# Choosing per query tile and head group which attention units compute their softmax denominators in the first score pass

A Trainium2 kernel in Tile, reviewed for correctness before it was run.

## The reference

~~~python
import numpy as np
import jax
import jax.numpy as jnp
def _softmax(x, axis=-1):
    return jax.nn.softmax(x, axis=axis)
def _gelu(x):
    return jax.nn.gelu(x, approximate=True)
def _silu(x):
    return jax.nn.silu(x)
def _sigmoid(x):
    return jax.nn.sigmoid(x)
def _layernorm(x, axis=-1, eps=1e-05):
    m = jnp.mean(x, axis=axis, keepdims=True)
    v = jnp.var(x, axis=axis, keepdims=True)
    return (x - m) / jnp.sqrt(v + eps)
def _scatter_add(tgt, idx, src, axis=0):
    return tgt.at[idx].add(src)
def _segment_sum(src, seg, n):
    return jax.ops.segment_sum(src, seg, n)
kernel_name = 'mk_macaron_d1_jaxref_r4_6a38c8'
def setup_inputs(seed: int=0):
    np.random.seed(seed)
    _w = jnp.asarray
    def _L0_attn_setup():
        import math
        import jax, jax.numpy as jnp
        import numpy as np
        D_MODEL = 1024
        N_HEADS = 32
        N_KV_HEADS = 8
        D_HEAD = D_MODEL // N_HEADS
        GROUP = N_HEADS // N_KV_HEADS
        ROPE = dict(rope_theta=500000.0, factor=32.0, hi_freq_factor=4.0, lo_freq_factor=1.0, original_context_length=2048)
        def _rope_cos_sin(head_dim, pos, dtype):
            idx = jnp.arange(0, head_dim, 2, dtype=jnp.float32) / head_dim
            freq = 1.0 / (2.0 * math.pi) * ROPE['rope_theta'] ** (-idx)
            factor, lo, hi = (ROPE['factor'], ROPE['lo_freq_factor'], ROPE['hi_freq_factor'])
            L0 = ROPE['original_context_length']
            freq_low, freq_high = (lo / L0, hi / L0)
            freq_scaled = jnp.where(freq < freq_low, freq / factor, freq)
            smooth = jnp.clip((L0 * freq - lo) / (hi - lo), 0.0, 1.0)
            freq_smooth = (1.0 - smooth) * (freq / factor) + smooth * freq
            is_mid = (freq >= freq_low) & (freq <= freq_high)
            freq = jnp.where(is_mid, freq_smooth, freq_scaled)
            phase = 2.0 * math.pi * pos.astype(jnp.float32)[:, None] * freq[None, :]
            emb = jnp.concatenate([phase, phase], axis=-1)
            return (jnp.cos(emb).astype(dtype), jnp.sin(emb).astype(dtype))
        def _rotate_half(x):
            h = x.shape[-1] // 2
            return jnp.concatenate([-x[..., h:], x[..., :h]], axis=-1)
        key = jax.random.key(seed)
        ks = jax.random.split(key, 5)
        B, T = (1, 512)
        s = 0.02
        return {'resid': jax.random.normal(ks[0], (B, T, D_MODEL), jnp.float32), 'Wq': jax.random.normal(ks[1], (D_MODEL, D_MODEL), jnp.float32) * s, 'Wk': jax.random.normal(ks[2], (D_MODEL, N_KV_HEADS * D_HEAD), jnp.float32) * s, 'Wv': jax.random.normal(ks[3], (D_MODEL, N_KV_HEADS * D_HEAD), jnp.float32) * s, 'Wo': jax.random.normal(ks[4], (D_MODEL, D_MODEL), jnp.float32) * s}
    _L0_attn_in = _L0_attn_setup()
    def _L0_ffn_setup():
        import jax, jax.numpy as jnp
        import numpy as np
        B, S, D_IN, D_OUT = (2, 512, 1024, 1024)
        E, K, R = (8, 2, 16)
        SCALING = 32.0 / 16.0
        key = jax.random.key(seed)
        ks = jax.random.split(key, 6)
        x = jax.random.normal(ks[0], (B, S, D_IN), dtype=jnp.float32)
        gate_w = jax.random.normal(ks[1], (E, D_IN), dtype=jnp.float32) * 0.02
        base_w = jax.random.normal(ks[2], (D_OUT, D_IN), dtype=jnp.float32) * 0.02
        base_b = jax.random.normal(ks[3], (D_OUT,), dtype=jnp.float32) * 0.02
        lora_A = jax.random.normal(ks[4], (E, R, D_IN), dtype=jnp.float32) * 0.02
        lora_B = jax.random.normal(ks[5], (E, D_OUT, R), dtype=jnp.float32) * 0.02
        return {'x': x, 'gate_w': gate_w, 'base_w': base_w, 'base_b': base_b, 'lora_A': lora_A, 'lora_B': lora_B}
    _L0_ffn_in = _L0_ffn_setup()
    _d = {'L0_attn_resid': _L0_attn_in['resid'], 'L0_attn_Wq': _L0_attn_in['Wq'], 'L0_attn_Wk': _L0_attn_in['Wk'], 'L0_attn_Wv': _L0_attn_in['Wv'], 'L0_attn_Wo': _L0_attn_in['Wo'], 'L0_ffn_gate_w': _L0_ffn_in['gate_w'], 'L0_ffn_base_w': _L0_ffn_in['base_w'], 'L0_ffn_base_b': _L0_ffn_in['base_b'], 'L0_ffn_lora_A': _L0_ffn_in['lora_A'], 'L0_ffn_lora_B': _L0_ffn_in['lora_B']}
    _x0 = _d['L0_attn_resid']
    _d['L0_attn_resid'] = jax.random.normal(jax.random.fold_in(jax.random.key(seed), 1), (2, 1024, 1024), dtype=_x0.dtype)
    del _x0
    return _d
def reference(L0_attn_resid, L0_attn_Wq, L0_attn_Wk, L0_attn_Wv, L0_attn_Wo, L0_ffn_gate_w, L0_ffn_base_w, L0_ffn_base_b, L0_ffn_lora_A, L0_ffn_lora_B):
    def _L0_attn_ref(resid, Wq, Wk, Wv, Wo):
        import math
        import jax, jax.numpy as jnp
        import numpy as np
        D_MODEL = 1024
        N_HEADS = 32
        N_KV_HEADS = 8
        D_HEAD = D_MODEL // N_HEADS
        GROUP = N_HEADS // N_KV_HEADS
        ROPE = dict(rope_theta=500000.0, factor=32.0, hi_freq_factor=4.0, lo_freq_factor=1.0, original_context_length=2048)
        def _rope_cos_sin(head_dim, pos, dtype):
            idx = jnp.arange(0, head_dim, 2, dtype=jnp.float32) / head_dim
            freq = 1.0 / (2.0 * math.pi) * ROPE['rope_theta'] ** (-idx)
            factor, lo, hi = (ROPE['factor'], ROPE['lo_freq_factor'], ROPE['hi_freq_factor'])
            L0 = ROPE['original_context_length']
            freq_low, freq_high = (lo / L0, hi / L0)
            freq_scaled = jnp.where(freq < freq_low, freq / factor, freq)
            smooth = jnp.clip((L0 * freq - lo) / (hi - lo), 0.0, 1.0)
            freq_smooth = (1.0 - smooth) * (freq / factor) + smooth * freq
            is_mid = (freq >= freq_low) & (freq <= freq_high)
            freq = jnp.where(is_mid, freq_smooth, freq_scaled)
            phase = 2.0 * math.pi * pos.astype(jnp.float32)[:, None] * freq[None, :]
            emb = jnp.concatenate([phase, phase], axis=-1)
            return (jnp.cos(emb).astype(dtype), jnp.sin(emb).astype(dtype))
        def _rotate_half(x):
            h = x.shape[-1] // 2
            return jnp.concatenate([-x[..., h:], x[..., :h]], axis=-1)
        B, T, _ = resid.shape
        q = (resid @ Wq).reshape(B, T, N_HEADS, D_HEAD).transpose(0, 2, 1, 3)
        k = (resid @ Wk).reshape(B, T, N_KV_HEADS, D_HEAD).transpose(0, 2, 1, 3)
        v = (resid @ Wv).reshape(B, T, N_KV_HEADS, D_HEAD).transpose(0, 2, 1, 3)
        cos, sin = _rope_cos_sin(D_HEAD, jnp.arange(T), resid.dtype)
        cos = cos[None, None]
        sin = sin[None, None]
        q = q * cos + _rotate_half(q) * sin
        k = k * cos + _rotate_half(k) * sin
        qg = q.reshape(B, N_KV_HEADS, GROUP, T, D_HEAD)
        att = jnp.einsum('bhgqd,bhkd->bhgqk', qg.astype(jnp.float32), k.astype(jnp.float32)) / math.sqrt(D_HEAD)
        causal = jnp.tril(jnp.ones((T, T), dtype=bool))
        att = jnp.where(causal[None, None, None], att, -jnp.inf)
        probs = jax.nn.softmax(att, axis=-1).astype(resid.dtype)
        ctx = jnp.einsum('bhgqk,bhkd->bhgqd', probs, v)
        out = ctx.reshape(B, N_HEADS, T, D_HEAD).transpose(0, 2, 1, 3).reshape(B, T, D_MODEL)
        return out @ Wo
    def _L0_ffn_ref(x, gate_w, base_w, base_b, lora_A, lora_B):
        import jax, jax.numpy as jnp
        import numpy as np
        B, S, D_IN, D_OUT = (2, 512, 1024, 1024)
        E, K, R = (8, 2, 16)
        SCALING = 32.0 / 16.0
        gate_logits = jnp.einsum('bsd,ed->bse', x, gate_w)
        weights, selected = jax.lax.top_k(gate_logits, K)
        weights = jax.nn.softmax(weights.astype(jnp.float32), axis=2).astype(x.dtype)
        result = jnp.einsum('bsd,od->bso', x, base_w) + base_b
        w_full = jnp.sum(jax.nn.one_hot(selected, E, dtype=x.dtype) * weights[..., None], axis=2)
        low = jnp.einsum('bsd,erd->ebsr', x, lora_A)
        lora_out = jnp.einsum('ebsr,eor,bse->bso', low, lora_B, w_full)
        result = result + SCALING * lora_out
        return result
    x = L0_attn_resid
    x = x + 0.5 * _L0_ffn_ref(_layernorm(x, axis=-1), L0_ffn_gate_w, L0_ffn_base_w, L0_ffn_base_b, L0_ffn_lora_A, L0_ffn_lora_B)
    x = x + _L0_attn_ref(_layernorm(x, axis=-1), L0_attn_Wq, L0_attn_Wk, L0_attn_Wv, L0_attn_Wo)
    x = x + 0.5 * _L0_ffn_ref(_layernorm(x, axis=-1), L0_ffn_gate_w, L0_ffn_base_w, L0_ffn_base_b, L0_ffn_lora_A, L0_ffn_lora_B)
    return x
_drawn_inputs = setup_inputs
def setup_inputs(seed=0):
    import zlib
    import numpy as np
    out = dict(_drawn_inputs(seed))
    spreads = {}
    factors = {'L0_attn_Wq': 4.614, 'L0_attn_Wk': 4.531, 'L0_ffn_base_b': 3.381}
    for name, (base, spread) in spreads.items():
        noise = np.random.default_rng([zlib.crc32(name.encode()), seed]).standard_normal(out[name].shape)
        drawn = base * np.exp(spread * noise) if base else spread * noise
        out[name] = jnp.asarray(drawn.astype(out[name].dtype))
    for name, factor in factors.items():
        out[name] = (out[name] * factor).astype(out[name].dtype)
    return out
~~~

## The kernel before

This version passed the check below.

~~~python
from collections import deque
from contextlib import ExitStack, nullcontext
import concourse.bass as bass
import concourse.tile as tile
from concourse import bass_isa, mybir
from concourse.masks import make_identity
from concourse._compat import with_exitstack
FP = mybir.dt.float32
FPR = mybir.dt.float32r
HP = mybir.dt.float16
I32 = mybir.dt.int32
AF = mybir.ActivationFunctionType
ALU = mybir.AluOpType
AX = mybir.AxisListType
B, T, D = 2, 1024, 1024
NH, NKV, DH, GRP = 32, 8, 32, 4
E, R = 8, 16
P = 128
KB = D // P
NT = B * T // P
TPB = T // P
EPS = 1e-5
XS = 1024.0
MROW = 32768.0
MLOW = 2048.0
NEG = 57344.0
LATE = TPB
ATT = [t for t in range(NT) if t != LATE] + [LATE]
LOOK = [6, 6, 4, 4, 3, 3, 3, 3]
BATCH = 4
SKEW = 2
AHEAD = 5
NEARLY = 3
NSUM = 2
LNS = 6.931471805599453
SB, LB = 3, 2
@with_exitstack
def kernel_body(
    ctx: ExitStack,
    tc: tile.TileContext,
    x_in: bass.AP,
    wb_in: bass.AP,
    a_in: bass.AP,
    g_in: bass.AP,
    lb_in: bass.AP,
    bias_in: bass.AP,
    wq_in: bass.AP,
    wk_in: bass.AP,
    wv_in: bass.AP,
    wo_in: bass.AP,
    cos_in: bass.AP,
    sin_in: bass.AP,
    out: bass.AP,
):
    nc = tc.nc
    xf = x_in.rearrange("b t d -> (b t) d")
    of = out.rearrange("b t d -> (b t) d")
    const = ctx.enter_context(tc.tile_pool(name="const", bufs=1))
    wres = ctx.enter_context(tc.tile_pool(name="wres", bufs=1))
    small = ctx.enter_context(tc.tile_pool(name="small", bufs=SB))
    xp = ctx.enter_context(tc.tile_pool(name="xp", bufs=5))
    fpool = ctx.enter_context(tc.tile_pool(name="f32", bufs=1))
    hlp = ctx.enter_context(tc.tile_pool(name="hl", bufs=2))
    tp = ctx.enter_context(tc.tile_pool(name="tp", bufs=4))
    dram = ctx.enter_context(tc.tile_pool(name="dram", bufs=1, space=bass.MemoryType.DRAM))
    p_dense = ctx.enter_context(tc.tile_pool(name="p_dense", bufs=2, space=bass.MemoryType.PSUM))
    p_misc = ctx.enter_context(tc.tile_pool(name="p_misc", bufs=1, space=bass.MemoryType.PSUM))
    rp = ctx.enter_context(tc.tile_pool(name="rp", bufs=1))
    stat = ctx.enter_context(tc.tile_pool(name="stat", bufs=1))
    p_s1 = ctx.enter_context(tc.tile_pool(name="p_s1", bufs=2, space=bass.MemoryType.PSUM))
    p_s2 = ctx.enter_context(tc.tile_pool(name="p_s2", bufs=2, space=bass.MemoryType.PSUM))
    p_av = ctx.enter_context(tc.tile_pool(name="p_av", bufs=1, space=bass.MemoryType.PSUM))
    rcp = ctx.enter_context(tc.tile_pool(name="rch", bufs=12))
    vp = ctx.enter_context(tc.tile_pool(name="va", bufs=TPB + 1))
    ident = const.tile([P, P], FP)
    make_identity(nc, ident)
    negid = const.tile([P, P], HP)
    nc.gpsimd.tensor_scalar(negid, ident, NEG, 0.0, ALU.mult, ALU.add)
    cmask = const.tile([P, P], HP)
    nc.gpsimd.memset(cmask, 0.0)
    nc.gpsimd.affine_select(
        out=cmask, in_=cmask, compare_op=ALU.is_ge, fill=-NEG, base=0,
        pattern=[[-1, P]], channel_multiplier=1,
    )
    tri = const.tile([P, E, E], FP)
    nc.gpsimd.memset(tri, 1.0)
    nc.gpsimd.affine_select(
        out=tri, in_=tri, compare_op=ALU.is_gt, fill=0.0, base=0,
        pattern=[[1, E], [-1, E]], channel_multiplier=0,
    )
    mhalf = const.tile([P, 1], FP)
    nc.gpsimd.memset(mhalf, -0.5)
    half = const.tile([P, 1], FP)
    nc.gpsimd.memset(half, 0.5)
    ones = const.tile([P, DH], FP)
    nc.gpsimd.memset(ones, 2.0**-10)
    identh = const.tile([P, P], HP)
    nc.gpsimd.tensor_scalar(identh, ident, 1.0, 0.0, ALU.mult, ALU.add)
    cosT = const.tile([P, TPB, DH // 2], FP)
    sinT = const.tile([P, TPB, DH], FP)
    bb = const.tile([P, D], FP)
    qst = [stat.tile([P, NH, P], HP, name=f"qst{j}") for j in range(2)]
    kst = stat.tile([P, NKV, P], HP)
    kts = stat.tile([P, TPB + 1, NKV, P], HP)
    wss = [stat.tile([P, 2, KB // 2, 512], HP, name=f"ws{j}") for j in range(3)]
    nc.gpsimd.memset(kst[:, :, 3 * DH : 3 * DH + 1], -MROW)
    nc.gpsimd.memset(kst[:, :, 3 * DH + 1 : 3 * DH + 2], -MROW / MLOW)
    nc.gpsimd.memset(kst[:, :, 3 * DH + 2 :], 0.0)
    xts, Ts = {}, {}
    pinned = [True]
    def pin(ins):
        if pinned[0]:
            tc.keep_in_program_order(ins)
    late = {}
    def load_x(t):
        xt = xp.tile([P, D], FP, name="xt")
        pin(nc.sync.dma_start(out=xt, in_=late["x"] if t == LATE and late else xf[bass.ts(t, P), :]))
        xts[t] = xt
    load_x(0)
    wb = wres.tile([P, 2, 2, KB, 512], HP)
    ag = wres.tile([P, 2, KB, P + E], HP)
    lbh = wres.tile([P, D], FPR)
    lbl = wres.tile([P, D], FPR)
    wstr = dram.tile([5, 2, P, 2, KB // 2, 512], HP)
    HK = KB // 2
    S, INV = {}, {}
    stream = deque()
    stage_ctx = ExitStack()
    stg = stage_ctx.enter_context(tc.tile_pool(name="stg", bufs=1))
    def piece(slot, srcs, h, eng):
        if slot < 0:
            st = wss[slot].rearrange("p a k n -> p (a k n)").bitcast(FP)
            st = st.rearrange("p (k n) -> p k n", n=512)
        elif slot >= 3:
            st = (qst + [kts[:, HK : 2 * HK]])[slot - 3]
            st = st.rearrange("p k h c -> p (k h c)" if slot == 5 else "p h c -> p (h c)")
            st = st.bitcast(FP).rearrange("p (k n) -> p k n", n=512)
        else:
            st = stg.tile([P, HK, 512], FP, name=f"st{slot}")
        c = 0
        for src in srcs:
            n = src.shape[1]
            ins = eng.dma_start(
                out=st[:, :, c : c + n],
                in_=src[h * (D // 2) : (h + 1) * (D // 2), :].rearrange("(k p) n -> p k n", p=P),
            )
            pin(ins)
            c += n
        return st
    def pow2(aps, junk, name):
        am = small.tile([P, 2], FP, name="am")
        for j, (ap, jk) in enumerate(zip(aps, junk)):
            nc.scalar.activation(jk, ap, AF.Square, accum_out=am[:, j : j + 1])
        sq = small.tile([P, 1], FP, name="sq")
        nc.gpsimd.tensor_tensor(sq, am[:, 0:1], am[:, 1:2], ALU.add)
        ar = small.tile([P, 1], FP, name="ar")
        nc.gpsimd.partition_all_reduce(ar, sq, P, bass_isa.ReduceOp.max)
        nc.gpsimd.tensor_scalar(ar, ar, 2.0**-120, 2.0**120, ALU.max, ALU.min)
        nc.gpsimd.tensor_tensor(ar, ar, half, ALU.pow)
        e = small.tile([P, 1], FP, name="e")
        nc.vector.tensor_scalar(e.bitcast(I32), ar.bitcast(I32), 0x7F800000, None, ALU.bitwise_and)
        tag = "_".join(map(str, name))
        s = const.tile([P, 1], FP, name="s_" + tag)
        nc.vector.reciprocal(s, e)
        nc.vector.tensor_scalar(s, s, 16384.0, None, ALU.mult)
        inv = const.tile([P, 1], FP, name="i_" + tag)
        nc.gpsimd.tensor_scalar(inv, e, 1.0 / 16384.0, 0.0, ALU.mult, ALU.add)
        S[name], INV[name] = s, inv
    marks = {}
    def mark(name):
        return tc.issue_after(marks[name].ins) if name else nullcontext()
    def split(hi, lo, src, s, k, after=(None, None)):
        if k % 4 == 3:
            nc.gpsimd.tensor_scalar(hi, src, s, 0.0, ALU.mult, ALU.add)
        else:
            with mark(after[0]):
                nc.scalar.activation(hi, src, AF.Copy, scale=s)
        with mark(after[1]):
            nc.vector.scalar_tensor_tensor(lo, src, s, hi, ALU.mult, ALU.subtract)
    def prep_base(n, sts):
        pow2(sts, [wb[:, n, 0, h * HK : (h + 1) * HK, :] for h in range(2)], ("b", n))
        for k in range(KB):
            after = (None, None)
            if n == 0 and k > 0:
                after = ("xn", "nb") if k == 1 else ("hi", "lo")
            split(wb[:, n, 0, k, :], wb[:, n, 1, k, :], sts[k // HK][:, k % HK, :], S["b", n], k, after)
        u = const.tile([P, 1], FP, name=f"uf{n}")
        nc.gpsimd.tensor_scalar(u, INV["b", n], 0.5 / XS, 0.0, ALU.mult, ALU.add)
        S["uf", n] = u
    def prep_gate(sts):
        pow2(sts, [ag[:, 0, h * HK : (h + 1) * HK, :] for h in range(2)], ("a",))
        for h in range(2):
            k = slice(h * HK, (h + 1) * HK)
            split(ag[:, 0, k], ag[:, 1, k], sts[h], S["a",], 0)
        cg = const.tile([P, 1], FP)
        nc.gpsimd.tensor_scalar(cg, INV["a",], 1.0 / XS, 0.0, ALU.mult, ALU.add)
        inva2 = const.tile([P, 1], FP)
        nc.gpsimd.tensor_scalar(inva2, INV["a",], 2.0, 0.0, ALU.mult, ALU.add)
        S["cg"], S["inva2"] = cg, inva2
    def prep_lora(st):
        for n in range(2):
            c = bass.ts(n, 512)
            nc.scalar.activation(lbh[:, c], st[:, c], AF.Copy, scale=S["b", n])
            nc.vector.scalar_tensor_tensor(
                lbl[:, c], st[:, c], S["b", n], lbh[:, c].bitcast(FP), ALU.mult, ALU.subtract
            )
        nc.scalar.mul(bb, bb, 0.5)
    KV = [wk_in, wv_in]
    CHUNKS = {
        2: (KV, [(("k",), 0, 256), (("v",), 256, 512)]),
        0: ([wq_in[:, 0:512]], [(("q", 0), 0, 512)]),
        1: ([wq_in[:, 512:1024]], [(("q", 1), 0, 512)]),
        3: ([wo_in[:, 0:512]], [(("o", 0), 0, 512)]),
        4: ([wo_in[:, 512:1024]], [(("o", 1), 0, 512)]),
    }
    staged, written = {}, set()
    def stage(ci, h, slot, eng):
        staged[ci, h] = piece(slot, CHUNKS[ci][0], h, eng)
    kth = kts[:, 0:HK].rearrange("p k h c -> p (k h c)")
    kth = kth.rearrange("p (a k n) -> p a k n", a=2, n=512)
    def prep_stream(ci, slots, after, keep):
        parts = CHUNKS[ci][1]
        sts = [staged.pop((ci, h)) for h in range(2)]
        sps = []
        for h in range(2):
            sps.append(wss[slots[h]] if slots[h] < 3 else kth)
            if h == 0:
                for name, c0, c1 in parts:
                    pow2([st[:, :, c0:c1] for st in sts], [sps[0][:, j, :, c0:c1] for j in range(2)], name)
                    yield
            sp = sps[h]
            for k in range(HK):
                for name, c0, c1 in parts:
                    split(sp[:, 0, k, c0:c1], sp[:, 1, k, c0:c1], sts[h][:, k, c0:c1], S[name], k)
                yield
            nc.scalar.dma_start(out=wstr[ci, h], in_=sp)
            if keep:
                stream.append((ci, sp))
            if after[h]:
                stage(*after[h], nc.sync)
            yield True
    def prep_rest():
        yield from prep_stream(2, (0, 1), [(1, 0, 0), (1, 1, 1)], True)
        yield from prep_stream(3, (2, 3), [(4, 0, 2), (4, 1, 5)], False)
        yield from prep_stream(0, (2, 0), [None, None], True)
        for j in range(2):
            nc.gpsimd.memset(qst[j][:, :, 3 * DH :], 0.0)
        yield from prep_stream(1, (1, 2), [None, None], True)
        yield from prep_stream(4, (0, 1), [None, None], False)
    def scales():
        for n in range(2):
            c = const.tile([P, 1], FP, name=f"cs{n}")
            nc.vector.scalar_tensor_tensor(
                c, INV["q", n], 2.0**26 / (DH**0.5), INV["k",], ALU.mult, ALU.mult
            )
            S["cs", n] = c
            m = const.tile([P, 1], FP, name=f"ncs{n}")
            nc.gpsimd.tensor_scalar(m, c, -1.0, 0.0, ALU.mult, ALU.add)
            S["ncs", n] = m
            u = const.tile([P, 1], FP, name=f"uo{n}")
            nc.vector.scalar_tensor_tensor(
                u, INV["v",], 1024.0, INV["o", n], ALU.mult, ALU.mult
            )
            S["uo", n] = u
    class Split:
        def __init__(self, n):
            self.hl = hlp.tile([P, 2 * D], HP, name="hl")
            self.tt = tp.tile([P, 2 * KB, P], HP, name="tt")
            self.n, self.done = n, 0
        def add(self, src, act=False):
            w, i = D // self.n, self.done
            src = src[:, i * w : (i + 1) * w]
            hi = self.hl[:, 2 * i * w : (2 * i + 1) * w]
            if act:
                marks["hi"] = nc.scalar.copy(hi, src)
            else:
                nc.gpsimd.tensor_scalar(hi, src, 1.0, 0.0, ALU.mult, ALU.add)
            marks["lo"] = nc.vector.tensor_tensor(self.hl[:, (2 * i + 1) * w : (2 * i + 2) * w], src, hi, ALU.subtract)
            m = 2 * KB // self.n
            pin(
                nc.sync.dma_start_transpose(
                    out=self.tt[:, i * m : (i + 1) * m, :], in_=self.hl[:, 2 * i * w : (2 * i + 2) * w]
                )
            )
            self.done += 1
        def high(self, k):
            m = KB // self.n
            return self.tt[:, k // m * 2 * m + k % m, :]
        def low(self, k):
            m = KB // self.n
            return self.tt[:, k // m * 2 * m + m + k % m, :]
    def layernorm(xt, act=False, n=1):
        st = small.tile([P, 2, 6], FP, name="bst")
        for c in range(2):
            nc.vector.bn_stats(st[:, c, :], xt[:, bass.ts(c, 512)])
        mv = small.tile([P, 2], FP, name="mv")
        nc.vector.bn_aggr(mv, st.rearrange("p a b -> p (a b)"))
        ve = small.tile([P, 1], FP, name="ve")
        nc.gpsimd.tensor_scalar(ve, mv[:, 1:2], EPS, None, ALU.add)
        r = small.tile([P, 1], FP, name="r")
        nc.gpsimd.tensor_tensor(r, ve, mhalf, ALU.pow)
        n1 = small.tile([P, 1], FP, name="n1")
        nc.vector.scalar_tensor_tensor(n1, ve, r, r, ALU.mult, ALU.mult)
        nc.vector.tensor_scalar(n1, n1, -0.5 * XS, 1.5 * XS, ALU.mult, ALU.add)
        rs = small.tile([P, 1], FP, name="rs")
        nc.vector.tensor_tensor(rs, n1, r, ALU.mult)
        nb = small.tile([P, 1], FP, name="nb")
        marks["nb"] = nc.vector.scalar_tensor_tensor(nb, mv[:, 0:1], -1.0, rs, ALU.mult, ALU.mult)
        xn = fpool.tile([P, D], FP, name="xn")
        sp = Split(n)
        for i in range(n):
            c = bass.ts(i, D // n)
            marks["xn"] = nc.scalar.activation(xn[:, c], xt[:, c], AF.Identity, bias=nb, scale=rs)
            sp.add(xn, act)
        return sp
    def dense(ps, tt, wsel, n=512, last=True):
        for k in range(KB):
            wh, wl = wsel(k)
            th, tl = tt.high(k), tt.low(k)
            nc.tensor.matmul(ps, lhsT=th, rhs=wh, start=(k == 0), stop=False)
            nc.tensor.matmul(ps, lhsT=th, rhs=wl, start=False, stop=False)
            nc.tensor.matmul(ps, lhsT=tl, rhs=wh, start=False, stop=(last and k == KB - 1))
            if k % 2 == 1:
                yield
    turn = [2]
    def prefetch(ci):
        for h in range(2):
            w = wss[turn[0] % 3]
            turn[0] += 1
            nc.sync.dma_start(out=w, in_=wstr[ci, h])
            stream.append((ci, w))
    order = deque()
    def dense_streamed(ps, tt, ci):
        halves = []
        for h in range(2):
            c, w = stream.popleft()
            assert c == ci
            halves.append(w)
        def wsel(k):
            w = halves[k // (KB // 2)]
            return w[:, 0, k % (KB // 2), :], w[:, 1, k % (KB // 2), :]
        yield from dense(ps, tt, wsel)
        if order:
            prefetch(order.popleft())
    def ffn(xt, tt, done):
        psa = p_misc.tile([P, 512], FP, name="misc")
        yield from dense(psa[:, 0 : P + E], tt, lambda k: (ag[:, 0, k, :], ag[:, 1, k, :]))
        nc.gpsimd.tensor_tensor(xt, xt, bb, ALU.add)
        lg = small.tile([P, E], FP, name="lg")
        nc.scalar.activation(lg, psa[:, P : P + E], AF.Copy, scale=S["cg"])
        nv = small.tile([P, 1], FP, name="nv")
        nc.vector.tensor_reduce(nv, lg, AX.X, ALU.max, negate=True)
        ex = small.tile([P, E], FP, name="ex")
        nc.scalar.activation(ex, lg, AF.Exp, bias=nv)
        fe = lg.unsqueeze(1).to_broadcast([P, E, E])
        ee = lg.unsqueeze(2).to_broadcast([P, E, E])
        lw = small.tile([P, E, R], FP, name="lw", bufs=1)
        gt, eq = lw[:, :, 0:E], lw[:, :, E : 2 * E]
        nc.vector.tensor_tensor(gt, fe, ee, ALU.is_gt)
        nc.vector.tensor_tensor(eq, fe, ee, ALU.is_equal)
        nc.vector.tensor_tensor(eq, eq, tri, ALU.mult)
        nc.vector.tensor_tensor(gt, gt, eq, ALU.add)
        rk = small.tile([P, E], FP, name="rk")
        nc.vector.tensor_reduce(rk, gt, AX.X, ALU.add)
        nc.vector.scalar_tensor_tensor(ex, rk, 1.5, ex, ALU.is_lt, ALU.mult)
        sm = small.tile([P, 1], FP, name="sm")
        nc.vector.tensor_reduce(sm, ex, AX.X, ALU.add)
        nc.vector.reciprocal(sm, sm)
        nc.vector.tensor_scalar(ex, ex, sm, S["inva2"], ALU.mult, ALU.mult)
        nc.vector.tensor_tensor(
            lw, psa[:, 0:P].rearrange("p (e r) -> p e r", r=R),
            ex.unsqueeze(2).to_broadcast([P, E, R]), ALU.mult,
        )
        yield True
        psb = [None, None]
        lh = ll = None
        for n in range(2):
            ps = p_dense.tile([P, 512], FP, name="pd")
            psb[n] = ps
            yield from dense(
                ps, tt, lambda k: (wb[:, n, 0, k, :], wb[:, n, 1, k, :]), last=False
            )
            if n == 0:
                pst = p_misc.tile([P, 512], FP, name="misc")
                nc.tensor.transpose(pst[:, 0:P], lw.rearrange("p e r -> p (e r)"), ident)
                lh = small.tile([P, P], FPR, name="lh", bufs=LB)
                ll = small.tile([P, P], FPR, name="ll", bufs=LB)
                nc.scalar.copy(lh, pst[:, 0:P])
                nc.vector.tensor_tensor(ll, pst[:, 0:P], lh.bitcast(FP), ALU.subtract)
                yield
            c = bass.ts(n, 512)
            nc.tensor.matmul(ps, lhsT=lh, rhs=lbh[:, c], start=False, stop=False)
            nc.tensor.matmul(ps, lhsT=lh, rhs=lbl[:, c], start=False, stop=False)
            nc.tensor.matmul(ps, lhsT=ll, rhs=lbh[:, c], start=False, stop=True)
            nc.vector.scalar_tensor_tensor(xt[:, c], ps, S["uf", n], xt[:, c], ALU.mult, ALU.add)
            done(n)
            if n == 0:
                yield True
    def stage_a1(t):
        tt = layernorm(xts[t], t < 2)
        yield
        def done(n):
            if n == 1:
                Ts["x2", t] = layernorm(xts[t])
                if t == LATE:
                    late["x"] = dram.tile([P, D], FP, name="xlate")
                    nc.sync.dma_start(out=late["x"], in_=xts.pop(t))
        yield from ffn(xts[t], tt, done)
        yield True
    def rope(ps, n, nh, i):
        qs = rp.tile([P, 16, DH], FP, name="qs")[:, 0:nh, :]
        nc.scalar.activation(qs, ps.rearrange("p (h d) -> p h d", d=DH), AF.Copy, scale=2.0**-23)
        t1 = rp.tile([P, 16, DH], FP, name="t1")[:, 0:nh, :]
        t2 = rp.tile([P, 16, DH], FP, name="t2")[:, 0:nh, :]
        H = DH // 2
        nc.vector.tensor_tensor(
            t1.rearrange("p h (a d) -> p (h a) d", a=2),
            qs.rearrange("p h (a d) -> p (h a) d", a=2),
            cosT[:, i, :].unsqueeze(1).to_broadcast([P, 2 * nh, H]), ALU.mult,
        )
        nc.gpsimd.tensor_tensor(
            t2[:, :, 0:H], qs[:, :, H:DH],
            sinT[:, i, 0:H].unsqueeze(1).to_broadcast([P, nh, H]), ALU.mult,
        )
        nc.gpsimd.tensor_tensor(
            t2[:, :, H:DH], qs[:, :, 0:H],
            sinT[:, i, H:DH].unsqueeze(1).to_broadcast([P, nh, H]), ALU.mult,
        )
        nc.vector.tensor_tensor(t1, t1, t2, ALU.add)
        return t1
    KT, VA, QS, CTX, CT = {}, {}, {}, {}, {}
    def kv_out(t, ps):
        i = t % TPB
        k1 = rope(ps[:, 0:256], 256, NKV, i)
        va = vp.tile([P, NKV, DH], FP, name="va")
        nc.scalar.activation(
            va, ps[:, 256:512].rearrange("p (g d) -> p g d", d=DH), AF.Copy, scale=2.0**-30
        )
        VA[t] = va
        ks = kst
        nc.scalar.copy(ks[:, :, 0:DH], k1)
        nc.vector.tensor_tensor(ks[:, :, DH : 2 * DH], k1, ks[:, :, 0:DH], ALU.subtract)
        nc.vector.tensor_copy(ks[:, :, 2 * DH : 3 * DH], ks[:, :, 0:DH])
        kt = kts[:, (t + TPB) % (TPB + 1)]
        nc.sync.dma_start_transpose(out=kt, in_=ks.rearrange("p g c -> p (g c)"))
        KT[t] = kt
    def q_out(t, n, ps):
        qs = QS[t] = qst[t % 2]
        q1 = rope(ps, 512, 16, t % TPB)
        h = slice(n * 16, n * 16 + 16)
        nc.scalar.copy(qs[:, h, 0:DH], q1)
        nc.vector.tensor_tensor(qs[:, h, 2 * DH : 3 * DH], q1, qs[:, h, 0:DH], ALU.subtract)
        nc.vector.tensor_copy(qs[:, h, DH : 2 * DH], qs[:, h, 0:DH])
        ready[t] = n + 1
        if t == LATE and n == 1:
            late["q"] = dram.tile([P, NH, P], HP, name="qlate")
            nc.sync.dma_start(out=late["q"], in_=qs)
    def stage_a2(t):
        tt = Ts.pop(("x2", t))
        for ci in (2, 0, 1):
            ps = p_dense.tile([P, 512], FP, name="pd")
            yield from dense_streamed(ps, tt, ci)
            if ci == 2:
                kv_out(t, ps)
            else:
                q_out(t, ci, ps)
            yield True
    def first_a2(ts):
        tts = [Ts.pop(("x2", t)) for t in ts]
        for ci in (2, 0, 1):
            pss = [p_dense.tile([P, 512], FP, name="pd") for t in ts]
            for h in range(2):
                c, w = stream.popleft()
                assert c == ci
                for tt, ps in zip(tts, pss):
                    for k in range(HK):
                        kk = h * HK + k
                        th, tl = tt.high(kk), tt.low(kk)
                        nc.tensor.matmul(ps, lhsT=th, rhs=w[:, 0, k, :], start=(kk == 0), stop=False)
                        nc.tensor.matmul(ps, lhsT=th, rhs=w[:, 1, k, :], start=False, stop=False)
                        nc.tensor.matmul(ps, lhsT=tl, rhs=w[:, 0, k, :], start=False, stop=(kk == KB - 1))
                yield
            for t, ps in zip(ts, pss):
                if ci == 2:
                    kv_out(t, ps)
                else:
                    q_out(t, ci, ps)
    def qt_load(t, g):
        q = qtp.tile([P, GRP, P], HP, name="qt")
        nc.sync.dma_start_transpose(
            out=q, in_=QS[t][:, g * GRP : (g + 1) * GRP, :].rearrange("p h c -> p (h c)")
        )
        return q
    def ring(t):
        return (t + TPB) % (TPB + 1)
    RC = {}
    def unit_s1(t, g):
        b0 = t - t % TPB
        L = t - b0 + 1
        q = Ts.pop(("q1", (t, g)))
        own = L > NSUM
        cs, ncs = S["cs", g // 4], S["ncs", g // 4]
        mx = small.tile([P, 2, GRP], FP, name="mx")
        nb = small.tile([P, 2, GRP], FP, name="nbx")
        su = small.tile([P, 2, GRP], FP, name="su")
        parts = 1 if L <= 4 else 2
        for c in range(parts):
            j0, n = 4 * c, min(4, L - 4 * c)
            nh = max(1, 4 // n)
            for h0 in range(0, GRP, nh):
                ps = p_s1.tile([P, 512], FP, name="s1")
                pv = ps[:, 0 : nh * n * P].rearrange("p (h k) -> p h k", h=nh)
                diag = j0 + n == L
                for h in range(nh):
                    j = 0
                    while j < n:
                        r, k = ring(b0 + j0 + j), 1
                        while j + k < n and ring(b0 + j0 + j + k) == r + k:
                            k += 1
                        nc.tensor.matmul(
                            pv[:, h, j * P : (j + k) * P], lhsT=q[0 : 3 * DH, h0 + h, :],
                            rhs=kts[0 : 3 * DH, r : r + k, g, :],
                            start=(h == 0 and j == 0), stop=(not diag and h == nh - 1 and j + k == n),
                            skip_group_check=True,
                        )
                        j += k
                if diag:
                    nc.tensor.matmul(
                        pv[:, :, (n - 1) * P :], lhsT=negid,
                        rhs=cmask.unsqueeze(1).to_broadcast([P, nh, P]),
                        start=False, stop=True, skip_group_check=True,
                    )
                hs = slice(h0, h0 + nh)
                nc.vector.tensor_reduce(mx[:, c, hs], pv, AX.X, ALU.max)
                if own:
                    nc.vector.tensor_scalar(nb[:, c, hs], mx[:, c, hs], ncs, -LNS, ALU.mult, ALU.add)
                    for h in range(nh):
                        junk = pp.tile([P, 512], HP, name="junk", bufs=1)
                        nc.scalar.activation(
                            junk[:, 0 : n * P], pv[:, h, :], AF.Exp, bias=nb[:, c, h0 + h : h0 + h + 1],
                            scale=cs, accum_out=su[:, c, h0 + h : h0 + h + 1],
                        )
                yield
        m, s = mx[:, 0, :], su[:, 0, :]
        if parts == 2:
            m = small.tile([P, GRP], FP, name="m4")
            nc.vector.tensor_tensor(m, mx[:, 0, :], mx[:, 1, :], ALU.max)
            nc.vector.tensor_tensor(mx, mx, m.unsqueeze(1).to_broadcast([P, 2, GRP]), ALU.subtract)
            nc.scalar.activation(mx, mx, AF.Exp, scale=cs)
            nc.vector.tensor_tensor(su, su, mx, ALU.mult)
            nc.vector.tensor_tensor(s, s, su[:, 1, :], ALU.add)
        hs = slice(g * GRP, (g + 1) * GRP)
        mh = QS[t][:, hs, 3 * DH]
        ml = QS[t][:, hs, 3 * DH + 1]
        m2 = small.tile([P, GRP], FP, name="m2")
        nc.gpsimd.tensor_scalar(m2, m, MLOW / MROW, 0.0, ALU.mult, ALU.add)
        nc.vector.tensor_scalar(mh, m, 1.0 / MROW, None, ALU.mult)
        nc.vector.scalar_tensor_tensor(ml, mh, -MLOW, m2, ALU.mult, ALU.add)
        Ts["q2", t, g] = qt_load(t, g)
        if own:
            rc = small.tile([P, GRP], FP, name="rc4")
            nc.vector.reciprocal(rc, s)
            rhl = rcp.tile([P, 2, GRP], HP, name="rhl")
            nc.gpsimd.tensor_scalar(rhl[:, 0, :], rc, 1.0, 0.0, ALU.mult, ALU.add)
            nc.gpsimd.tensor_tensor(rhl[:, 1, :], rc, rhl[:, 0, :], ALU.subtract)
            RC[t, g] = rhl
    pend = deque()
    ready = {}
    avt = [None, None]
    class Context:
        def __init__(self):
            self.tt = tp.tile([P, 2 * KB, P], HP, name="tt")
        def high(self, k):
            return self.tt[:, k, :]
        def low(self, k):
            return self.tt[:, KB + k, :]
    def av_batch():
        t, g, L, us = pend.popleft()
        own = L > NSUM
        if us[0][0] == 0:
            avt[0] = p_av.tile([P, 2, P], FP, name="av")
        av = avt[0]
        last = us[-1][0] == L - 1
        first = us[0][0] == 0
        run = []
        for j, p32 in reversed(us):
            for i, w in enumerate((VA[t - t % TPB + j][:, g, :], ones)[: 1 if own else 2]):
                for h in range(GRP):
                    rows = slice(h * DH, (h + 1) * DH)
                    run.append((av[rows, i, :], w, p32[:, h, :], (0, h * DH)))
            if own and first and len(run) == GRP:
                rhl = RC.pop((t, g))
                for i in range(2):
                    for h in range(GRP):
                        rows = slice(h * DH, (h + 1) * DH)
                        run.append((av[rows, 1, :], rhl[:, i, h : h + 1].to_broadcast([P, DH]), identh, (0, h * DH)))
        prev = None
        for n, (o, w, r, pos) in enumerate(run):
            with ExitStack() as st:
                if prev is not None:
                    st.enter_context(tc.high_priority())
                    st.enter_context(tc.issue_after(prev.ins))
                prev = nc.tensor.matmul(
                    o, lhsT=w, rhs=r, start=(first and n < GRP), stop=(last and n == len(run) - 1),
                    skip_group_check=True, tile_position=pos,
                )
        if own and first:
            avt[1] = pp.tile([P, P], FP, name="rt", bufs=2)
            nc.scalar.copy(avt[1], av[:, 1, :])
        if last:
            o2 = pp.tile([P, P], FP, name="o2", bufs=2)
            if own:
                nc.vector.tensor_tensor(o2, av[:, 0, :], avt[1], ALU.mult)
            else:
                o = pp.tile([P, 2, P], FP, name="o", bufs=1)
                nc.scalar.copy(o, av)
                nc.vector.reciprocal(o[:, 1, :], o[:, 1, :])
                nc.vector.tensor_tensor(o2, o[:, 0, :], o[:, 1, :], ALU.mult)
            if t not in CTX:
                CTX[t] = Context()
            c = CTX[t]
            nc.scalar.copy(c.high(g), o2)
            nc.gpsimd.tensor_tensor(c.low(g), o2, c.high(g), ALU.subtract)
            if g == NKV - 1:
                CT[t] = CTX.pop(t)
    def av_add(t, g, j, L, p32):
        if not pend or len(pend[-1][3]) == BATCH or pend[-1][0:2] != (t, g):
            pend.append((t, g, L, []))
        pend[-1][3].append((j, p32))
        after = 0
        while len(pend) > 1:
            after = sum(len(b[3]) for b in list(pend)[1:])
            if after < SKEW:
                break
            av_batch()
    s2_ins = []
    def behind(g, n):
        while True:
            if len(s2_ins) > n:
                with tc.issue_after(s2_ins[-1 - n]):
                    v = next(g, 0)
            else:
                v = next(g, 0)
            if v == 0:
                return
            yield v
    def unit_s2(t, g):
        b0 = t - t % TPB
        L = t - b0 + 1
        q = Ts.pop(("q2", t, g))
        cs = S["cs", g // 4]
        for j in range(L):
            ps = p_s2.tile([P, GRP, P], FP, name="s2")
            ins = nc.tensor.matmul(
                ps.rearrange("p h k -> p (h k)"), lhsT=KT[b0 + j][:, g, :],
                rhs=q.rearrange("p h k -> p (h k)"), start=True, stop=True,
            )
            s2_ins.append(ins.ins)
            p32 = pp.tile([P, GRP, P], FP, name="p32", bufs=8)
            nc.scalar.activation(p32, ps, AF.Exp, scale=cs)
            if j == L - 1:
                nc.gpsimd.affine_select(
                    out=p32, in_=p32, compare_op=ALU.is_ge, fill=0.0, base=0,
                    pattern=[[0, GRP], [1, P]], channel_multiplier=-1,
                )
            av_add(t, g, j, L, p32)
            yield
    def stage_c1(t):
        while t not in CT:
            av_batch()
        tt = CT.pop(t)
        xt = xts[t]
        for n in range(2):
            ps = p_dense.tile([P, 512], FP, name="pd")
            yield from dense_streamed(ps, tt, 3 + n)
            c = bass.ts(n, 512)
            nc.vector.scalar_tensor_tensor(xt[:, c], ps, S["uo", n], xt[:, c], ALU.mult, ALU.add)
            if n == 0:
                yield True
        Ts["x3", t] = layernorm(xt)
        yield True
    def stage_c2(t):
        xt = xts[t]
        def done(n):
            if t == LATE:
                c = bass.ts(n, 512)
                nc.sync.dma_start(out=of[bass.ts(t, P), c], in_=xt[:, c])
            elif n == 1:
                nc.sync.dma_start(out=of[bass.ts(t, P), :], in_=xt)
        yield from ffn(xt, Ts.pop(("x3", t)), done)
        xts.pop(t)
        for u in {LATE - 1: (t + 5, t + 6), NT - 5: (LATE,), LATE: ()}.get(t, (t + 5,)):
            if u < NT:
                load_x(u)
        yield True
    def roundrobin(gens):
        gens = list(gens)
        while gens:
            for g in list(gens):
                try:
                    next(g)
                    yield
                except StopIteration:
                    gens.remove(g)
    agst = wss[0].rearrange("p a k n -> p (a k n)").bitcast(FP)
    agst = agst.rearrange("p (a k n) -> p a k n", a=2, n=256)[:, :, :, 0 : P + E]
    for h in range(2):
        for src, c in ((a_in, slice(0, P)), (g_in, slice(P, P + E))):
            pin(
                nc.sync.dma_start(
                    out=agst[:, h, :, c],
                    in_=src[h * (D // 2) : (h + 1) * (D // 2), :].rearrange("(k p) n -> p k n", p=P),
                )
            )
    gst = [agst[:, h] for h in range(2)]
    b0 = [piece(h - 2, [wb_in[:, 0:512]], h, nc.sync) for h in range(2)]
    load_x(1)
    a1 = [stage_a1(t) for t in range(3)]
    next(a1[0])
    prep_gate(gst)
    b1 = [piece(3 + h, [wb_in[:, 512:1024]], h, nc.sync) for h in range(2)]
    lst = xp.tile([P, D], FP, name="xt")
    pin(nc.sync.dma_start(out=lst, in_=lb_in))
    load_x(2)
    next(a1[1])
    pin(nc.sync.dma_start(out=bb, in_=bias_in.partition_broadcast(P)))
    prep_base(0, b0)
    stage(2, 0, 0, nc.scalar)
    stage(2, 1, 1, nc.scalar)
    prep_base(1, b1)
    prep_lora(lst)
    stage(3, 0, 2, nc.sync)
    stage(3, 1, 5, nc.sync)
    stage(0, 0, 3, nc.sync)
    stage(0, 1, 4, nc.sync)
    next(a1[2])
    pin(nc.sync.dma_start(out=cosT, in_=cos_in.rearrange("(i p) d -> p i d", p=P)))
    pin(nc.sync.dma_start(out=sinT, in_=sin_in.rearrange("(i p) d -> p i d", p=P)))
    load_x(3)
    pinned[0] = False
    pr = prep_rest()
    def chunk(g):
        for end in g:
            yield
            if end:
                return
    START = (0, 0, 1, 1, 0, 1, 2, 2, 2, "f", "f", "f", "f", "f", "f")
    f2 = None
    for t in START:
        if t == "f":
            f2 = f2 or first_a2([0, 1])
            while not stream:
                next(pr)
            next(f2)
            continue
        for _ in chunk(a1[t]):
            if len(stream) < 3:
                next(pr, None)
    for _ in f2:
        pass
    for _ in pr:
        pass
    scales()
    stage_ctx.close()
    qtp = ctx.enter_context(tc.tile_pool(name="qt", bufs=5, reuse_waits="tile"))
    pp = ctx.enter_context(tc.tile_pool(name="pp", bufs=2, reuse_waits="tile"))
    units = [(t, g) for t in ATT for g in range(NKV)]
    gens = {}
    def flush(_):
        while pend:
            av_batch()
        yield True
    STAGES = {"a1": stage_a1, "a2": stage_a2, "c1": stage_c1, "c2": stage_c2, "av": flush}
    SIZE = {"a1": 5.3, "a2": 5, "c1": 5.5, "c2": 5.3, "av": 0}
    def chunks(p):
        for key in p:
            if key not in gens:
                gens[key] = STAGES[key[0]](key[1])
            for end in gens[key]:
                yield
                if end:
                    break
    NORMAL = "c2 c2 c2 a2 c1 a2 a1 c1 a2 a1 a1"
    SEQS = {
        2: "a2 c2 c2 c2 c1 c1 a2 a2",
        LATE: "c2 c2 c2 av a1 a2 a1 c1 a2 c1 a2 a1",
        LATE + 1: "c2 c2 a2 a2 a1 a1 a1 a2 c2",
        LATE + 2: "a2 c1 a2 a1 c1 a2 a1 a1",
        NT - 2: "c2 c2 a2 c1 a2 c1 a2",
        NT - 1: "c2- c2 c1 c2 c1 c2",
    }
    def plan(s):
        if s == 0:
            return [("a1", 3)] * 3 + [("a1", 4)] * 3
        if s == NT:
            return (
                [("c2", NT - 2)] * 2 + [("av", s)] + [("c1", NT - 1)] * 2
                + [("c2", NT - 2)] * 1 + [("c1", LATE)] * 2
                + [("c2", NT - 1)] * 3 + [("c2", LATE)] * 3
            )
        tile = {
            "a2": s + 1 if 2 <= s + 1 < NT else None,
            "a1": s + 2 if 5 <= s + 2 < NT else None,
            "c1": s - 1 if s - 1 != LATE else None,
            "c2": s - 2 if s >= 2 else None,
            "c2-": s - 3,
            "c2+": s - 1,
            "av": s,
        }
        return [(k[:2], tile[k]) for k in SEQS.get(s, NORMAL).split() if tile[k] is not None]
    plans = [plan(s) for s in range(NT + 1)]
    for p in plans:
        left = {}
        for k, t in p:
            if k in ("a2", "c1"):
                order.append(left.setdefault((k, t), [2, 0, 1] if k == "a2" else [3, 4]).pop(0))
    def qt1(u):
        if u < len(units):
            Ts["q1", units[u]] = qt_load(*units[u])
    maxima = [0]
    def look(u):
        while maxima[0] < min(u, len(units)):
            v = maxima[0]
            maxima[0] += 1
            if v + 1 < u or u % (LATE * NKV):
                qt1(v + 1)
            yield from unit_s1(*units[v])
    def step(s):
        p = plans[s]
        for k, t in p:
            if k == "a1" and t in xts and (k, t) not in gens:
                gens[k, t] = stage_a1(t)
                next(gens[k, t])
        npieces = sum(SIZE[k] for k, _ in p)
        dn = behind(chunks(p), 3 * AHEAD if s < NEARLY else AHEAD)
        if s == LATE:
            t = ATT[s]
            while ready.get(t, 0) < 1:
                next(dn)
            u = s * NKV
            qt1(u)
            for _ in look(u + LOOK[t % TPB]):
                next(dn, None)
                next(dn, None)
            for _ in dn:
                pass
            return
        t = s if s < NT else LATE
        pos = ATT.index(t) * NKV
        if s == NT:
            npieces = 8
        nslots = (t % TPB + 1) * NKV
        done = 0
        slot = 0
        for g in range(NKV):
            u = pos + g + 1 + LOOK[t % TPB]
            if s == LATE - 1:
                u = min(u, LATE * NKV)
            if s == NT - 1 and g == 3:
                QS[LATE] = qst[LATE % 2]
                nc.sync.dma_start(out=QS[LATE], in_=late["q"])
            if u < len(units) and units[u][0] != t and s < NT - 1:
                while s != LATE - 1 and ready.get(units[u][0], 0) < (1 if units[u][1] < 4 else 2):
                    next(dn)
                    done += 1
            s1 = look(u)
            for _ in unit_s2(t, g):
                next(s1, None)
                slot += 1
                while done < npieces * slot / nslots:
                    next(dn, None)
                    done += 1
            for _ in s1:
                pass
        for _ in dn:
            pass
    load_x(4)
    prefetch(order.popleft())
    qt1(0)
    for _ in look(LOOK[0]):
        pass
    for s in range(NT + 1):
        step(s)
_OUTS = [((2, 1024, 1024), "float32")]
def _rope_tables():
    import math
    import numpy as np
    f = np.float32
    idx = np.arange(0, DH, 2, dtype=f) / f(DH)
    freq = f(1.0 / (2.0 * math.pi)) * np.power(f(500000.0), -idx, dtype=f)
    factor, lo, hi, l0 = 32.0, 1.0, 4.0, 2048
    scaled = np.where(freq < f(lo / l0), freq / f(factor), freq)
    smooth = np.clip((f(l0) * freq - f(lo)) / f(hi - lo), f(0.0), f(1.0))
    mid = (f(1.0) - smooth) * (freq / f(factor)) + smooth * freq
    freq = np.where((freq >= f(lo / l0)) & (freq <= f(hi / l0)), mid, scaled)
    phase = (f(2.0 * math.pi) * np.arange(T, dtype=f))[:, None] * freq[None, :]
    cos, sin = np.cos(phase), np.sin(phase)
    return (
        np.ascontiguousarray(cos.astype(f)),
        np.ascontiguousarray(np.concatenate([-sin, sin], axis=-1).astype(f)),
    )
def kernel(**inputs):
    import numpy as _np
    import concourse.bacc as _bacc
    import concourse.tile as _tile
    from concourse import mybir as _mybir
    from concourse.bass_utils import run_bass_kernel_spmd as _run
    cos, sin = _rope_tables()
    lay = {
        "x": inputs["L0_attn_resid"],
        "wb": inputs["L0_ffn_base_w"].T,
        "la": inputs["L0_ffn_lora_A"].reshape(E * R, D).T,
        "gw": inputs["L0_ffn_gate_w"].T,
        "lb": inputs["L0_ffn_lora_B"].transpose(0, 2, 1).reshape(E * R, D),
        "bias": inputs["L0_ffn_base_b"],
        "wq": inputs["L0_attn_Wq"],
        "wk": inputs["L0_attn_Wk"],
        "wv": inputs["L0_attn_Wv"],
        "wo": inputs["L0_attn_Wo"],
        "cos": cos,
        "sin": sin,
    }
    nc = _bacc.Bacc("TRN2", target_bir_lowering=False, num_devices=1)
    arrays, args = {}, []
    for name, a in lay.items():
        a = _np.ascontiguousarray(a)
        arrays[f"in_{name}_dram"] = a
        args.append(nc.dram_tensor(f"in_{name}_dram", a.shape, _mybir.dt.from_np(a.dtype), kind="ExternalInput").ap())
    for i, (shape, dtype) in enumerate(_OUTS):
        dt = _mybir.dt.from_np(_np.dtype(dtype))
        args.append(nc.dram_tensor(f"out_{i}_dram", shape, dt, kind="ExternalOutput").ap())
    with _tile.TileContext(nc, schedule_with_timeline_sim=True) as tc:
        kernel_body(tc, *args)
    r = _run(nc, [arrays], core_ids=[0])
    got = tuple(r.results[0][f"out_{i}_dram"] for i in range(len(_OUTS)))
    return got[0]
~~~

## The change

The threshold `NSUM` becomes a table `OWN` of bit masks, indexed by the number of key tiles and by head group. A set bit makes `unit_s1` take the softmax denominator from an extra exponential pass on ScalarE. A clear bit leaves the denominator to TensorE, through the `ones` matmuls in `av_batch`. Long rows then mix the two methods across head groups, which shares the denominator work between ScalarE and TensorE.

~~~diff
--- before.py
+++ after.py
@@ -30,9 +30,9 @@
 BATCH = 4
 SKEW = 2
 AHEAD = 5
 NEARLY = 3
-NSUM = 2
+OWN = [0, 0, 255, 255, 0b01101101, 0b01101101, 0b01010101, 0b01010101]
 LNS = 6.931471805599453
 SB, LB = 3, 2
 @with_exitstack
 def kernel_body(
@@ -497,9 +497,9 @@
     def unit_s1(t, g):
         b0 = t - t % TPB
         L = t - b0 + 1
         q = Ts.pop(("q1", (t, g)))
-        own = L > NSUM
+        own = OWN[L - 1] >> g & 1
         cs, ncs = S["cs", g // 4], S["ncs", g // 4]
         mx = small.tile([P, 2, GRP], FP, name="mx")
         nb = small.tile([P, 2, GRP], FP, name="nbx")
         su = small.tile([P, 2, GRP], FP, name="su")
@@ -575,9 +575,9 @@
         def low(self, k):
             return self.tt[:, KB + k, :]
     def av_batch():
         t, g, L, us = pend.popleft()
-        own = L > NSUM
+        own = OWN[L - 1] >> g & 1
         if us[0][0] == 0:
             avt[0] = p_av.tile([P, 2, P], FP, name="av")
         av = avt[0]
         last = us[-1][0] == L - 1
~~~

## The check

The check is the build for the chip, then a run in the instruction-level simulator with its race detector on. The run must end, and the outputs must be finite and agree with the reference within bounds. The ways it can end:

A. it passes
B. a data race: two accesses to the same memory (SBUF, PSUM or DRAM) that nothing orders, a PSUM bank conflict among them
C. a semaphore race: a wait that different increments can meet, or an increment or clear that is not ordered with a wait and can change what the wait sees
D. deadlock or hang: instructions wait on each other for ever, whether the build finds the cycle, the simulator stops, or the run times out
E. NaN or inf turns up in an output or on the way
F. wrong values: finite, but they differ from the reference by more than the check allows
G. a read of memory that was never written or still holds another tile's data, or an access out of bounds
H. the build refuses the kernel: no space, an operand or instruction that the hardware rules do not allow, or a check of the builder such as low-precision accumulation
I. the chip stops the program with an error

## The review, before the run

**What the table says.** `own = OWN[L - 1] >> g & 1` parses as `(OWN[L-1] >> g) & 1`.
- L = 1, 2 gives 0 for every group, and L = 3, 4 gives 1 for every group, both as before.
- L = 5, 6 uses 0b01101101, so groups 1, 4, 7 are now not own.
- L = 7, 8 uses 0b01010101, so groups 1, 3, 5, 7 are not own.

Per batch element that is 2·3 + 2·4 = 14 units, 28 in all. Each has `own` false and L > 4, a combination the old rule `L > NSUM` could never produce.

**`su` in `unit_s1`: least trust.** `su` is a fresh `small.tile([P, 2, GRP], FP, name="su")` for each unit. Its only initial writer is `accum_out=su[:, c, h0 + h : h0 + h + 1]`, inside `if own:`. `parts = 1 if L <= 4 else 2`, so every new unit has `parts == 2`.

The block `if parts == 2:` does not test `own`. It runs `nc.vector.tensor_tensor(su, su, mx, ALU.mult)` and then `nc.vector.tensor_tensor(s, s, su[:, 1, :], ALU.add)`. Before the change `parts == 2` implied `own`, so both halves of `su` were always filled. Now the multiply is the first access to the tile, and it reads all 8 columns of `su`.

The first case is t = 4, g = 1 (L = 5, mask bit 1 clear). The multiply both reads and writes `su`, so the tile gets its slot at that instruction. No write precedes the read.

The pool has `SB` = 3 slots. Units t = 2 and t = 3 wrote 16 `su` tiles and (4, 0) wrote the 17th, so this 18th tile reuses a slot. The previous holder was an L = 4 unit, which wrote only `su[:, 0, :]`. Column half 0 therefore still holds an earlier tile's sums, and half 1 may never have been written. The simulator refuses such a read. That the result is dropped, since `s` is used only under the later `if own:`, does not help: the instruction is still issued.

**`mx` and `m`.** `tensor_reduce(mx[:, c, hs], ...)` runs for both parts whatever `own` is. The maximum, subtract and Exp are all fed. Safe.

**`nb` and `junk`.** They are written and read only inside `if own:`. Safe.

**`RC` pairing.** `RC[t, g]` is set under `own` in `unit_s1` and popped under `own` in `av_batch`. Both compute it from the same L and g, so there is no missing key or leftover. Fewer `rhl` tiles are live than before, against 12 slots.

**PSUM `av`, not own, several batches.** `BATCH` is 4, so L = 5..8 takes two batches, which is new for this path.
- In the first batch the first four matmuls (i = 0, h = 0..3) have `start=(first and n < GRP)`, one per 32-partition quadrant.
- As the Trainium skill's PSUM page says, a starting matmul clears the written bits of the whole bank on its quadrants, so the i = 1 columns are overwritten on first use and added to afterwards.
- The second batch starts nothing and accumulates both halves. `avt[0]` is replaced only when `us[0][0] == 0`. Safe.

**Finish.** At `last`, a unit that is not own copies both halves to `o`, takes the reciprocal and multiplies. `o` already existed for L ≤ 2, so no new space is needed.

**Scale.** `ones` is 2^-10, giving 1024/sum. The own path subtracts `LNS` = ln 1024 inside the exponent, also giving 1024/sum. They agree, so values would be right if the run got that far.

**Order and deadlock.** `p32` allocation, the `pend` batches, `stream` and the plan counts are unchanged. The extra TensorE work sits in the same `issue_after` chain with no new wait. No new DRAM or DMA access appears.

**Alternatives.** The builder could reject the unwritten operand itself (H). The untouched half could be reported as NaN (E). A plain pass needs the read to go unnoticed.

A 3%, B 1%, C 1%, D 2%, E 6%, F 1%, G 80%, H 5%, I 1%

Forecast: G

## The result

The version read memory that it had not written, or went out of bounds.

~~~text
RuntimeError: Attempt to read data for sbuf tensor su_4460 (id: 750) accessed memory that's potentially conflicting with
  - su_3988 (line 505, id: 678)
~~~

## The repair

A later version passed the same check. Against the failing version:

~~~diff
--- before.py
+++ after.py
@@ -545,6 +545,7 @@
         if parts == 2:
             m = small.tile([P, GRP], FP, name="m4")
             nc.vector.tensor_tensor(m, mx[:, 0, :], mx[:, 1, :], ALU.max)
+        if parts == 2 and own:
             nc.vector.tensor_tensor(mx, mx, m.unsqueeze(1).to_broadcast([P, 2, GRP]), ALU.subtract)
             nc.scalar.activation(mx, mx, AF.Exp, scale=cs)
             nc.vector.tensor_tensor(su, su, mx, ALU.mult)
~~~

## Why

**The cause.** In `unit_s1` the tile `su` has one writer that depends on nothing earlier: `accum_out=su[:, c, h0 + h : h0 + h + 1]` on the ScalarE Exp, inside `if own:`. The combination of the two halves sits under a different condition, `if parts == 2:`. Its line `nc.vector.tensor_tensor(su, su, mx, ALU.mult)` reads all of `su`.

Before the change these conditions were nested. `parts = 1 if L <= 4 else 2` makes `parts == 2` mean L ≥ 5, and `own = L > NSUM` with `NSUM = 2` is true for every such L. The combine step could therefore rely on both halves having been filled, although nothing on its own line said so.

**What the change broke.** `own = OWN[L - 1] >> g & 1` lets `own` be 0 with L ≥ 5. In 0b01101101 (L = 5, 6) bits 1, 4 and 7 are clear. In 0b01010101 (L = 7, 8) bits 1, 3, 5 and 7 are clear. That is 3 + 3 + 4 + 4 = 14 units for each batch element.

In such a unit:

1. `su = small.tile([P, 2, GRP], FP, name="su")` makes a new tile.
2. The score loop fills `mx`. It skips the Exp, so it writes nothing to `su`.
3. `parts == 2` holds. `mx` is turned into the rescaling factors, and the multiply is the first instruction to touch `su`. It reads the tile before any write.

The pool `small` has `SB` = 3 slots for this name, and units with `own` set have already used them. The slot still carries bytes of an earlier `su`. The simulator refuses the read and names both tiles: `su_4460` is being read, in conflict with `su_3988`.

**The repair.** The added line `if parts == 2 and own:` splits the block. The maximum `m` stays under `parts == 2`, where every long unit needs it for `mh`, `ml` and `m2`. The multiply and the add on `su` now run only where the Exp pass has written both halves, so a unit that is not own issues no instruction on `su`.

This cures the fault, because the reading instruction is gone. No filler write was added to satisfy the check. The values lost were never wanted: after the combine step `s` is read only by `nc.vector.reciprocal(rc, s)`, itself under `if own:`.

The guard also covers the subtract and Exp on `mx`. They had no part in the fault, since `mx` was filled. Their result feeds only `su`, so without `own` they were idle work.

The table `OWN` and the matching line in `av_batch` are unchanged in the version that passed. The mixed choice of method, including the two-batch path with `ones`, is therefore sound under this check.

**Not settled.** The message prints neither the instruction nor the unit. That the multiply is the reader follows from its being the first access in code order. Counting the code, the first unit of this kind is t = 4, g = 1. Which unit owned `su_3988` is not shown.

## On a chip

By the code, a chip would probably give the right result: the multiply would read whatever bytes the slot holds, and its product stays in `su` and its view `s`, which a unit without `own` does not use after the add. The cost would be four useless instructions in each such unit. This rests on the code alone; no chip run is shown.

## The review in hindsight

The forecast was right. The deciding step was to set the guard of the writer against the guard of the reader: "The block `if parts == 2:` does not test `own`", with the remark that `parts == 2` had implied `own` before the change. Listing the clear mask bits for L > 4 showed that the new combination really occurs, and the review also saw that a discarded result does not excuse the read.

One claim went further than the code allows. "The previous holder was an L = 4 unit" takes the three slots to be handed out in rotation. The slot comes from a free pool, and the message names `su_3988` without saying which unit made it. The conclusion does not need that detail, because any earlier `su` in the slot brings the same refusal.

## What to carry to other kernels

When a flag that used to follow from one quantity comes to depend on a second one, list every block guarded by either one and look for code that relied on the old implication. For each tile, compare the condition on its first write with the condition on every read. A VectorE instruction whose result is thrown away still reads its operands, and the simulator refuses it if those bytes belong to an earlier tile.
